# A change to a kernel

A Trainium2 kernel in Tile. Each change is traced through the code before it is run; then its result is given, and at the end why.

## The inputs

From the reference program:

~~~python
kernel_name = 'mk_metaformer_d2_conv_nchw128_67af74'
~~~

The reference program's inputs, by name, type and shape:

~~~text
x: float32 [4, 128, 128, 128]
L0_conv_w_off: float32 [18, 128, 3, 3]
L0_conv_w_conv: float32 [128, 128, 3, 3]
L0_ffn_router_w: float32 [128, 8]
L0_ffn_router_b: float32 [8]
L0_ffn_expert_w: float32 [8, 128, 128]
L0_ffn_expert_b: float32 [8, 128]
L1_conv_alphas: float32 [128, 128]
L1_conv_betas: float32 [128, 128]
L1_ffn_gate_w: float32 [64, 128]
L1_ffn_gate_b: float32 [64]
L1_ffn_weight1: float32 [64, 129, 512]
L1_ffn_weight2: float32 [64, 513, 128]
~~~

## The kernel

This version passes the check below. Parts that the changes do not touch are left out, as marked.

~~~python
from contextlib import ExitStack
import concourse.bass as bass
import concourse.tile as tile
from concourse import mybir
from concourse.masks import make_identity
from concourse._compat import with_exitstack
F32 = mybir.dt.float32
I32 = mybir.dt.int32
U32 = mybir.dt.uint32
AF = mybir.ActivationFunctionType
ALU = mybir.AluOpType
AX = mybir.AxisListType
PSUM = bass.MemoryType.PSUM
DRAM = bass.MemoryType.DRAM
P = 128
NB = 4
NTOK = P * P
E0 = 8
E1 = 64
RUNS = 64
# ... lines 21 to 26 stand in the diff
RB = 8
# ... lines 28 to 33 stand in the diff
FILL = "fill"
DONE = "done"
class InOrder:
    def __init__(self, tc, engine):
        self.tc, self.engine = tc, engine
# ... lines 39 to 43 left out
class Engines:
    def __init__(self, tc):
        nc = tc.nc
        self.tensor, self.vector = InOrder(tc, nc.tensor), InOrder(tc, nc.vector)
        self.scalar, self.gpsimd = InOrder(tc, nc.scalar), InOrder(tc, nc.gpsimd)
        self.sync = InOrder(tc, nc.sync)
class Turns:
    def __init__(self):
        self.slot = 0
        self.hop = 1
# ... lines 54 to 61 stand in the diff
            self.jobs.remove(one)
            return False
        one[2] = what is FILL
        one[1] = self.slot + (0 if one[2] else what)
        return True
    def steps(self):
        for one in self.jobs[:]:
            while one[1] <= self.slot and not one[2]:
                if not self.resume(one):
                    break
# ... lines 72 to 78 stand in the diff
                    return
                self.fill()
                if not self.resume(one):
                    break
def row_groups():
    groups = []
    for g in range(31):
        y, z = 1 + 2 * g, 126 - 2 * g
        groups.append(([y, y + 1, z, z + 1], [3, 2, 1, 0], [(0, y, 2), (2, z, 2)]))
    groups.append(([63, 64, 65, 0], [2, 1, 0, 3], [(0, 63, 3), (3, 0, 1)]))
    return groups
# ... lines 90 to 92 left out
    (_, y, n), (_, z, _) = runs
# ... lines 94 to 102 left out
def metaformer_kernel(
# ... lines 104 to 115 left out
    weight1: bass.AP,
    weight2: bass.AP,
    out: bass.AP,
):
    nc = tc.nc
    out_cm = out.rearrange("b c h w -> b c (h w)")
    const = ctx.enter_context(tc.tile_pool(name="const", bufs=1))
    dram = ctx.enter_context(tc.tile_pool(name="dram", bufs=1, space=DRAM))
    ident = const.tile([P, P], F32, name="ident")
    make_identity(nc, ident)
    eps_c = const.tile([P, 1], F32, name="eps_c")
# ... lines 127 to 169 stand in the diff
        def bank(shape, name):
            return p_x.tile(shape, F32, name=name, tag="bank")
        eng = Engines(tc)
        turns = Turns()
        sums = p_s.tile([P, 4, P], F32, name="sums")
        spread = p_s.tile([P, 2, 4, 4 * TAPS], F32, name="spread")
        class Image:
            def __init__(self, b):
                self.b = b
                self.table = tabs.tile([TW * TC, 2 * P], F32, name=f"table{b}", tag="table")
                self.grid = self.table.rearrange("(i j) e -> i j e", j=TC)
                self.index = pw.tile([P, P, TAPS], I32, name=f"index{b}", tag="index")
                self.weight = {}
                self.xc = {}
                self.z = {}
                self.tails = {}
                self.read = self.normed = self.continued = self.sent = 0
                self.offsets = self.placed = 0
                self.left = 0
            def load(self, t):
                self.xc[t] = pa.tile([P, RB, P], F32, name="xc", tag="xc")
                eng.sync.dma_start(
                    out=self.xc[t], in_=x[self.b, :, t * RB : (t + 1) * RB, :]
                )
            def border(self):
                eng.sync.dma_start(
                    out=self.grid[0:P, 0 : TC : TC - 1, :],
                    in_=zeros.rearrange("p (j e) -> p j e", j=2),
                )
                eng.sync.dma_start(
                    out=self.grid[P:TW, 0 : TC : TC - 1, :],
                    in_=zeros[0:1].rearrange("p (j e) -> p j e", j=2),
                )
        first = Image(0)
        first.load(0)
        first.load(1)
        woff_sb = wts.tile([P, 3, 6 * TAPS], F32, name="woff_sb")
        nc.sync.dma_start(out=woff_sb, in_=w_off)
        wconv_sb = wts.tile([P, TAPS, P], F32, name="wconv_sb")
        nc.sync.dma_start(out=wconv_sb, in_=w_conv)
        rw_sb = wts.tile([P, E0], F32, name="rw_sb")
        nc.sync.dma_start(out=rw_sb, in_=router_w)
        rb_bc = wts.tile([P, E0], F32, name="rb_bc")
        nc.sync.dma_start(out=rb_bc, in_=router_b.unsqueeze(0).to_broadcast([P, E0]))
        ew_sb = wts.tile([P, E0, P], F32, name="ew_sb")
        nc.sync.dma_start(out=ew_sb, in_=expert_w.rearrange("e d c -> d e c"))
        eb_sb = wts.tile([4 * E0, 4, P], F32, name="eb_sb")
        nc.vector.memset(eb_sb, 0.0)
        for s in range(4):
            nc.sync.dma_start(out=eb_sb[s * E0 : (s + 1) * E0, s, :], in_=expert_b)
        zeros = wts.tile([P, 4 * P], F32, name="zeros")
        nc.vector.memset(zeros, 0.0)
        pads = [wts.tile([P, 4, P + 2], F32, name=f"pad{i}") for i in range(3)]
        for pad in pads:
# ... lines 224 to 234 stand in the diff
        for base in (0, -P):
            nc.gpsimd.affine_select(
                out=flip,
                in_=flip,
                compare_op=ALU.not_equal,
# ... lines 240 to 244 left out
        iota_i = pb.tile([P, RUNS * TOPK], I32, name="iota_i", tag="junk", bufs=1)
# ... lines 246 to 249 left out
        by = wts.tile([P, CB, TAPS], F32, name="by")
# ... lines 251 to 259 left out
        def stats_tile(pool, n, tag):
            return pool.tile([P, n, 2], F32, name=f"{tag}_mv", tag=f"{tag}_mv")
        def stats(pool, src, mv, tag):
            st = pool.tile([P, 6], F32, name=f"{tag}_st", tag=f"{tag}_st")
            eng.vector.bn_stats(st, src)
            eng.vector.bn_aggr(mv, st)
        def scales(pool, mv, n, eps, tag):
            r = pool.tile([P, n], F32, name=f"{tag}_rs", tag=f"{tag}_rs")
            eng.scalar.activation(r, mv[:, :, 1], AF.Sqrt, bias=eps)
            yield 1
            eng.vector.reciprocal(r, r)
            nb = pool.tile([P, n], F32, name=f"{tag}_nb", tag=f"{tag}_nb")
            eng.vector.scalar_tensor_tensor(nb, mv[:, :, 0], -1.0, r, ALU.mult, ALU.mult)
            return r, nb
        def normalise(src, dst, n, rn):
            r, nb = rn
            for i in range(n):
                eng.scalar.activation(
                    dst(i), src(i), AF.Identity, bias=nb[:, i : i + 1], scale=r[:, i : i + 1]
                )
        def transposes(src, n, by=None):
            tr = bank([P, n, P], "tr")
# ... lines 282 to 295 left out
        def block(im, t):
            while im.continued < t - 1 or im.sent < t - 1 or im.read < 2 * t:
                yield 1
            last = t == P // RB
# ... lines 300 to 312 left out
            def half(h):
# ... lines 314 to 427 left out
            py = pt.tile([P, CB, TAPS], F32, name="py", tag="py")
# ... lines 429 to 431 left out
            px = pt.tile([P, CB, TAPS], F32, name="px", tag="px")
# ... lines 433 to 458 left out
            def __init__(self, im, number, rows, minus, runs):
                self.im, self.b, self.number = im, im.b, number
                self.rows, self.minus, self.runs = rows, minus, runs
# ... lines 462 to 498 left out
        class Row:
            def __init__(self, group, s):
                self.group, self.s = group, s
                self.y = group.rows[s]
        class Chunk:
            def __init__(self, row, k0):
                self.row, self.k0 = row, k0
                self.shared = k0 > 0
            def gather(self):
                self.g = pg.tile([P, 3, 4, P], F32, name="g", tag="g")
                for i in range(3):
                    k = self.k0 + i
                    eng.gpsimd.indirect_dma_start(
                        out=self.g[:, i].rearrange("p s c -> p (s c)"),
                        out_offset=None,
                        in_=self.row.group.im.table,
                        in_offset=bass.IndirectOffsetOnAxis(
# ... lines 516 to 544 left out
            def moved(self):
                group, s = self.row.group, self.row.s
                if s == 0:
                    group.sT = pb.tile([P, 3, 4, P], F32, name="sT", tag="sT")
                eng.scalar.copy(group.sT[:, :, s, :], self.tr)
                if s == 3:
                    turns.start(group.convolved(self.k0, group.sT))
        exps = []
        def mixed(group):
            b, minus, runs = group.b, group.minus, group.runs
            x1T = pb.tile([P, 4, P], F32, name="x1T", tag="x1T", bufs=3)
            eng.scalar.copy(x1T, sums)
            yield 1
            yield FILL
            tr = transposes(lambda i: x1T[:, i, :], 4)
            yield turns.hop
            x1 = pb.tile([P, 4, P], F32, name="x1", tag="x1", bufs=5)
            eng.scalar.copy(x1, tr)
            yield 1
            mv = stats_tile(pb, 4, "b")
            for s in range(4):
                if s == 2:
                    yield 1
                stats(pb, x1[:, s, :], mv[:, s, :], "b")
            yield FILL
            pl = bank([P, 4, E0], "pl")
# ... lines 571 to 573 left out
            rs = pb.tile([P, 4], F32, name="b_rs", tag="b_rs")
            eng.scalar.activation(rs, mv[:, :, 1], AF.Sqrt, bias=eps_t)
# ... lines 576 to 582 left out
            m8 = pb.tile([P, 4, E0], F32, name="m8", tag="m8")
            i8 = pb.tile([P, 4, E0], U32, name="i8", tag="i8")
            for s in range(4):
                eng.vector.max(out=m8[:, s, :], in_=lg[:, s, :])
            share = pb.tile([P, 4, 2], F32, name="share", tag="share")
# ... lines 588 to 643 left out
            mv = stats_tile(pb, 4, "c")
# ... lines 645 to 665 left out
            rn = yield from scales(pb, mv, 4, eps_c, "c")
# ... lines 667 to 671 left out
            tr = transposes(lambda i: xn1[:, i, :], 4, by=flip)
# ... lines 673 to 685 left out
            mv = stats_tile(pb, 4, "d")
# ... lines 687 to 691 left out
            rn = yield from scales(pb, mv, 4, eps_t, "d")
            for s, rows in runs_of(runs, lambda y, n: x2_cols(b)[:, y * P : (y + n) * P], P):
                eng.sync.dma_start(out=rows, in_=x2[:, s, :].rearrange("p s c -> p (s c)"))
            yield 1
            tn2 = pb.tile([P, 4, P], F32, name="tn2", tag="tn2", bufs=1)
            normalise(lambda i: x2[:, i, :], lambda i: tn2[:, i, :], 4, rn)
            yield 1
            yield FILL
            tr = transposes(lambda i: tn2[:, i, :], 4)
            yield turns.hop
            tn2T = pb.tile([P, 4, P], F32, name="tn2T", tag="tn2T", bufs=1)
# ... lines 703 to 750 stand in the diff
                    iota,
                    place[:, k : k + 1],
                    best_at[p].rearrange("p r k -> p (r k)"),
                    ALU.is_equal,
                    ALU.mult,
                    accum_out=row[:, k : k + 1],
                )
                yield 1
            run, over, whole = small("run"), small("over"), small("whole", dtype=I32)
            def floor_of(n):
# ... lines 761 to 763 left out
                eng.vector.tensor_tensor(over, run, over, ALU.is_gt)
                eng.vector.tensor_tensor(run, run, over, ALU.subtract)
            floor_of((place, 1.0 / TOPK))
            yield 1
            eng.vector.tensor_scalar(over, run, RUNS / 2.0, None, ALU.is_gt)
            eng.vector.scalar_tensor_tensor(over, run, 2.0, over, ALU.mult, ALU.add)
            eng.vector.tensor_scalar(over, over, -1.0, 0.0, ALU.add, ALU.max)
            eng.vector.scalar_tensor_tensor(row, over, float(P), row, ALU.mult, ALU.add)
            yield 1
            floor_of((row, 1.0 / P))
# ... lines 774 to 792 stand in the diff
        images = {0: first}
        first.border()
        turns.start(table_of(first, pitch=5))
        while turns.jobs:
# ... lines 797 to 802 stand in the diff
                    if b in images and images[b].left:
                        raise ValueError("a table is late")
                    group = Group(images[b], number, rows_of, minus, runs)
                    group.begin()
                    four = [Row(group, s) for s in range(4)]
                    for k0 in range(0, TAPS, 3):
                        for row in four:
                            chunk = Chunk(row, k0)
# ... lines 811 to 814 left out
        turns.hop = 2
# ... lines 816 to 818 left out
        while n < total + 3 or turns.jobs:
# ... lines 820 to 826 left out
            if n + 1 < total:
                chunk[n + 1].weighted()
            if 0 <= n - 2 < total:
                chunk[n - 2].moved()
            turns.steps()
            if n >= 0 and n + 3 < total and (n + 3) % 12 == 0:
                chunk[n + 3].row.group.weights((n + 3) // 12 % 2)
            if n + 1 < total and chunk[n + 1].shared:
                chunk[n + 1].weighted_too()
            if 0 <= n < total:
# ... lines 837 to 842 stand in the diff
                chunk.append(next(source))
# ... lines 844 to 1051 stand in the diff
    from concourse.bass_utils import run_bass_kernel_spmd
    w_off = inputs["L0_conv_w_off"].transpose(1, 3, 2, 0).reshape(P, 3, 6 * TAPS)
    w_conv = inputs["L0_conv_w_conv"].transpose(1, 2, 3, 0).reshape(P, TAPS, P)
    given = {
        "x": inputs["x"],
        "w_off": w_off,
        "w_conv": w_conv,
        "router_w": inputs["L0_ffn_router_w"],
        "router_b": inputs["L0_ffn_router_b"],
        "expert_w": inputs["L0_ffn_expert_w"],
# ... lines 1062 to 1070 left out
    for name, a in given.items():
        a = np.ascontiguousarray(a)
        arrays[f"in_{name}"] = a
        args.append(
            nc.dram_tensor(
# ... lines 1076 to 1078 left out
    args.append(nc.dram_tensor("out_0", (NB, P, P, P), F32, kind="ExternalOutput").ap())
# ... lines 1080 to 1083 left out
~~~

## The check

Each version is built for the chip and then run in the instruction-level simulator with its race detector on. The run must end, and the outputs must be finite and agree with the reference within bounds. A version can fail by a data race, a semaphore race, a deadlock, NaN or inf, wrong values, a read of memory that it has not written, or a refusal by the build. The simulator fills memory that was never written with NaN and refuses most reads of bytes that still belong to an earlier tile. Tile gives a tile its slot at its first write; tiles of one tag take their slots in the order in which the code first writes them, while other ready work may be reordered; a deadlock over slots is found when the kernel is built.

## Change 1, to the kernel above

~~~diff
--- before.py
+++ after.py
@@ -21,6 +21,10 @@
 HID = 512
 NJ = HID // P
 TOPK = 8
+KEPT = TOPK // 2
+EC = 4
+NC = E1 // EC
+LATE = NB - 1
 TAPS = 9
 EPS_C = 1e-6
 EPS_T = 1e-5
@@ -28,6 +32,7 @@
 CB = 16
 TW = P + 1
 TC = P + 2
+OWN = 9
 AHEAD = 7
 BANKS = 6
 BLOCK = 64
@@ -54,8 +59,8 @@
         self.routed = 0
         self.jobs = []
         self.filled = {}
-    def start(self, job, wait=0):
-        self.jobs.append([job, self.slot + wait, False])
+    def start(self, job, wait=0, later=False):
+        self.jobs.append([job, self.slot + wait, False, later])
     def resume(self, one):
         what = next(one[0], DONE)
         if what is DONE:
@@ -72,7 +77,7 @@
     def fill(self):
         self.filled[self.slot] = self.filled.get(self.slot, 0) + 1
     def fills(self, spare):
-        for one in self.jobs[:]:
+        for one in sorted(self.jobs, key=lambda one: one[3]):
             while one[2]:
                 taken = sum(self.filled.get(self.slot - i, 0) for i in range(self.hop))
                 if taken + spare >= BANKS or self.filled.get(self.slot, 0) + 2 >= BANKS:
@@ -127,43 +132,25 @@
     nc.vector.memset(eps_c, EPS_C)
     eps_t = const.tile([P, 1], F32, name="eps_t")
     nc.vector.memset(eps_t, EPS_T)
-    x2_d = [dram.tile([2 * NTOK, P], F32, name=f"x2_d{p}") for p in range(NB // 2)]
+    x2_d = [dram.tile([NTOK, P], F32, name=f"x2_d{b}") for b in range(NB)]
     def x2_cols(b):
-        half = x2_d[b // 2][b % 2 * NTOK : (b % 2 + 1) * NTOK, :]
-        return half.rearrange("(x y) c -> x (y c)", y=P)
-    best = [const.tile([P, RUNS, TOPK], F32, name=f"best{p}") for p in range(NB // 2)]
-    best_at = [const.tile([P, RUNS, TOPK], U32, name=f"best_at{p}") for p in range(NB // 2)]
-    token = [const.tile([P, TOPK], F32, name=f"token{p}") for p in range(NB // 2)]
-    index = [const.tile([P, TOPK], I32, name=f"index{p}") for p in range(NB // 2)]
-    val = [const.tile([P, TOPK], F32, name=f"val{p}") for p in range(NB // 2)]
+        return x2_d[b].rearrange("(x y) c -> x (y c)", y=P)
+    best = [const.tile([P, RUNS, TOPK], F32, name=f"best{i}") for i in range(2)]
+    best_at = [const.tile([P, RUNS, TOPK], U32, name=f"best_at{i}") for i in range(2)]
+    nmax = [const.tile([P, P // 4], F32, name=f"nmax{i}") for i in range(2)]
+    esum = [const.tile([P, P // 4], F32, name=f"esum{i}") for i in range(2)]
     iota = const.tile([P, RUNS * TOPK], F32, name="iota")
-    nmax = [const.tile([P, P // 4], F32, name=f"nmax{p}") for p in range(NB // 2)]
-    esum = [const.tile([P, P // 4], F32, name=f"esum{p}") for p in range(NB // 2)]
-    def rstd_of(pool, mv, n, eps, tag):
-        r = pool.tile([P, n], F32, name=f"{tag}_rs", tag=f"{tag}_rs")
-        nc.scalar.activation(r, mv[:, :, 1], AF.Sqrt, bias=eps)
-        nc.vector.reciprocal(r, r)
-        return r
-    def layernorm(pool, src, dst, n, eps, tag):
-        st = pool.tile([P, n, 6], F32, name=f"{tag}_st", tag=f"{tag}_st")
-        mv = pool.tile([P, n, 2], F32, name=f"{tag}_mv", tag=f"{tag}_mv")
-        for i in range(n):
-            nc.vector.bn_stats(st[:, i, :], src(i))
-            nc.vector.bn_aggr(mv[:, i, :], st[:, i, :])
-        r = rstd_of(pool, mv, n, eps, tag)
-        nb = pool.tile([P, n], F32, name=f"{tag}_nb", tag=f"{tag}_nb")
-        nc.vector.scalar_tensor_tensor(nb, mv[:, :, 0], -1.0, r, ALU.mult, ALU.mult)
-        for i in range(n):
-            nc.scalar.activation(
-                dst(i), src(i), AF.Identity, bias=nb[:, i : i + 1], scale=r[:, i : i + 1]
-            )
+    token = [const.tile([P, KEPT], F32, name=f"token{b}") for b in range(NB)]
+    index = [const.tile([P, KEPT], I32, name=f"index{b}") for b in range(NB)]
+    val = [const.tile([P, KEPT], F32, name=f"val{b}") for b in range(NB)]
     with ExitStack() as main:
         wts = main.enter_context(tc.tile_pool(name="wts", bufs=1))
-        pa = main.enter_context(tc.tile_pool(name="pa", bufs=2))
-        pt = main.enter_context(tc.tile_pool(name="pt", bufs=1))
-        pw = main.enter_context(tc.tile_pool(name="pw", bufs=2))
-        pg = main.enter_context(tc.tile_pool(name="pg", bufs=AHEAD))
+        phase_a, sampling = (main.enter_context(ExitStack()) for _ in range(2))
+        pa = phase_a.enter_context(tc.tile_pool(name="pa", bufs=2, side="right"))
+        pt = phase_a.enter_context(tc.tile_pool(name="pt", bufs=1, side="right"))
         pb = main.enter_context(tc.tile_pool(name="pb", bufs=2))
+        pw = sampling.enter_context(tc.tile_pool(name="pw", bufs=2))
+        pg = sampling.enter_context(tc.tile_pool(name="pg", bufs=AHEAD))
         p_x = main.enter_context(tc.tile_pool(name="p_x", bufs=BANKS, space=PSUM))
         p_s = main.enter_context(tc.tile_pool(name="p_s", bufs=1, space=PSUM))
         tabs = main.enter_context(tc.tile_pool(name="tabs", bufs=2, space=DRAM))
@@ -224,11 +211,10 @@
             nc.vector.memset(pad, 0.0)
         aT_sb = wts.tile([P, P], F32, name="aT_sb")
         nc.sync.dma_start(out=aT_sb, in_=alphas)
-        gwT_sb = wts.tile([P, 2, 2 * E1], F32, name="gwT_sb")
-        nc.vector.memset(gwT_sb, 0.0)
+        gwT_sb = wts.tile([P, 2 * E1], F32, name="gwT_sb")
         gb_sb = wts.tile([P, 1], F32, name="gb_sb")
         for h in range(2):
-            nc.sync.dma_start(out=gwT_sb[:, h, h * E1 : (h + 1) * E1], in_=gate_w)
+            nc.sync.dma_start(out=gwT_sb[:, h * E1 : (h + 1) * E1], in_=gate_w)
             nc.sync.dma_start(out=gb_sb[h * E1 : (h + 1) * E1], in_=gate_b.unsqueeze(1))
         flip = wts.tile([P, P], F32, name="flip")
         nc.gpsimd.memset(flip, 0.0)
@@ -703,48 +689,57 @@
             eng.scalar.copy(tn2T, tr)
             yield 1
             yield FILL
-            p, h = divmod(b, 2)
-            half = slice(h * E1, (h + 1) * E1)
+            p = b % 2
             pq = bank([P, 4, P], "pq")
-            eng.tensor.matmul(pq, lhsT=gwT_sb[:, h, :], rhs=tn2T, start=True, stop=True)
+            eng.tensor.matmul(pq, lhsT=gwT_sb, rhs=tn2T, start=True, stop=True)
             yield turns.hop
             if len(exps) > 1:
                 exponentials()
             lq = pb.tile([P, 4, P], F32, name="lq", tag="lq")
-            eng.scalar.activation(lq[half], pq[half], AF.Identity, bias=gb_sb[half])
-            yield 1
-            tops = [best[p][half, (y + 1) // 2, :] for _, y, _ in runs]
+            eng.scalar.activation(lq, pq, AF.Identity, bias=gb_sb)
+            yield 1
+            tops = [best[p][:, (y + 1) // 2, :] for _, y, _ in runs]
             for i, (s, y, n) in enumerate(runs):
-                run = lq[half, s : s + n, :].rearrange("p s c -> p (s c)")
+                run = lq[:, s : s + n, :].rearrange("p s c -> p (s c)")
                 eng.vector.max(out=tops[i], in_=run)
                 eng.vector.max_index(
-                    out=best_at[p][half, (y + 1) // 2, :], in_max=tops[i], in_values=run
+                    out=best_at[p][:, (y + 1) // 2, :], in_max=tops[i], in_values=run
                 )
             g = slice(group.number, group.number + 1)
-            low = nmax[p][half, g]
+            low = nmax[p][:, g]
             eng.vector.tensor_tensor(low, tops[0][:, 0:1], tops[1][:, 0:1], ALU.max)
             eng.vector.tensor_scalar(low, low, -1.0, None, ALU.mult)
-            last = h == 1 and group.number + 1 == len(groups)
-            exps.append((lq[half], low, esum[p][half, g], p if last else None))
+            last = group.number + 1 == len(groups)
+            exps.append((lq, low, esum[p][:, g], b if last else None))
             if turns.routed == NB * len(groups):
                 yield 1
                 exponentials()
         def exponentials():
             while exps:
-                logits, low, total, pair = exps.pop(0)
+                logits, low, total, image = exps.pop(0)
                 eng.scalar.activation(logits, logits, AF.Exp, bias=low, accum_out=total)
-                if pair is not None:
-                    turns.start(chosen(pair), 1)
-        def chosen(p):
-            small = lambda name, n=TOPK, dtype=F32: pb.tile([P, n], dtype, name=name, tag=name, bufs=1)
+                if image is not None:
+                    turns.start(chosen(image), 1)
+        def chosen(b):
+            p = b % 2
+            small = lambda name, n=KEPT, dtype=F32: pb.tile([P, n], dtype, name=name, tag=name, bufs=1)
             found = best[p].rearrange("p r k -> p (r k)")
-            m8, i8 = small("top8"), small("top8_at", dtype=U32)
+            m8, i8 = small("top8", TOPK), small("top8_at", TOPK, U32)
             eng.vector.max(out=m8, in_=found)
             eng.vector.max_index(out=i8, in_max=m8, in_values=found)
             yield 1
-            place, row = small("place"), token[p]
-            eng.vector.tensor_copy(place, i8)
-            for k in range(TOPK):
+            place, row, top = small("place"), token[b], small("top")
+            for h in range(2):
+                half, mine = slice(h * E1, (h + 1) * E1), slice(h * KEPT, (h + 1) * KEPT)
+                eng.vector.tensor_copy(place[half], i8[half, mine])
+                eng.vector.tensor_copy(top[half], m8[half, mine])
+            low = small("low", 1)
+            eng.vector.tensor_scalar(low, m8[:, 0:1], -1.0, None, ALU.mult)
+            yield 1
+            ex, tot = small("ex", P // 4), small("tot", 1)
+            eng.scalar.activation(ex, nmax[p], AF.Exp, scale=-1.0, bias=low)
+            eng.scalar.activation(val[b], top, AF.Exp, bias=low)
+            for k in range(KEPT):
                 junk = pb.tile([P, RUNS * TOPK], F32, name="junk", tag="junk", bufs=1)
                 eng.vector.scalar_tensor_tensor(
                     junk,
@@ -774,19 +769,267 @@
             yield 1
             eng.vector.scalar_tensor_tensor(row, run, -float(P), row, ALU.mult, ALU.add)
             eng.vector.scalar_tensor_tensor(row, row, float(P), run, ALU.mult, ALU.add)
-            eng.vector.tensor_scalar(row[E1:P], row[E1:P], float(NTOK), None, ALU.add)
-            eng.vector.tensor_copy(index[p], row)
-            yield 1
-            low, ex, tot = small("low", 1), small("ex", P // 4), small("tot", 1)
-            eng.vector.tensor_scalar(low, m8[:, 0:1], -1.0, None, ALU.mult)
-            yield 1
-            eng.scalar.activation(ex, nmax[p], AF.Exp, scale=-1.0, bias=low)
-            eng.scalar.activation(val[p], m8, AF.Exp, bias=low)
+            eng.vector.tensor_copy(index[b], row)
             yield 1
             eng.vector.tensor_tensor(ex, ex, esum[p], ALU.mult)
             eng.vector.tensor_reduce(tot, ex, AX.X, ALU.add)
             eng.vector.reciprocal(tot, tot)
-            eng.vector.tensor_scalar(val[p], val[p], tot, None, ALU.mult)
+            eng.vector.tensor_scalar(val[b], val[b], tot, None, ALU.mult)
+            known.add(b)
+        known, pooled = set(), set()
+        class Weights:
+            def __init__(self, room):
+                self.room, self.tiles, self.loaded = room, {}, 0
+            def load(self, upto):
+                while self.loaded < min(upto, 2 * NC):
+                    i = self.loaded
+                    layer, c = divmod(i, NC)
+                    some = slice(c * EC, (c + 1) * EC)
+                    self.tiles[i] = self.room(i)
+                    eng.sync.dma_start(
+                        out=self.tiles[i],
+                        in_=weight2[some, 0:HID, :].rearrange("e (p j) o -> p e (j o)", j=NJ)
+                        if layer
+                        else weight1[some, 0:P, :].rearrange("e d h -> d e h"),
+                    )
+                    self.loaded += 1
+        class Experts:
+            def __init__(self, bs, weights, depth, pace):
+                self.bs, self.weights, self.depth, self.pace = bs, weights, depth, pace
+                m = self.m = len(bs)
+                self.given = late.tile([P, E1 * m + 32], F32, name="given", tag="given", bufs=1)
+                eng.vector.memset(self.given, 0.0)
+                self.units = late.tile([P, NJ, E1 * m + 32], F32, name="units", tag="units", bufs=1)
+                eng.vector.memset(self.units[:, :, E1 * m :], 0.0)
+                self.outT = late.tile([P, m, 2, E1], F32, name="outT", tag="outT", bufs=1)
+                self.tok, self.share, self.done = {}, {}, []
+            def lead(self):
+                return AHEAD + 2 if turns.hop > 1 else 0
+            def start(self):
+                for b in self.bs:
+                    turns.start(self.taken(b), later=True)
+                turns.start(self.network(), later=True)
+            def taken(self, b):
+                while b not in known:
+                    yield 1
+                yield self.lead()
+                tok = self.tok[b] = late.tile([P, KEPT, P], F32, name=f"tok{b}", tag=f"tok{b % LATE}", bufs=1)
+                for k in range(KEPT):
+                    eng.gpsimd.indirect_dma_start(
+                        out=tok[:, k, :],
+                        out_offset=None,
+                        in_=x2_d[b],
+                        in_offset=bass.IndirectOffsetOnAxis(ap=index[b][:, k : k + 1], axis=0),
+                    )
+                if self.lead():
+                    yield 4
+                mv = stats_tile(late, KEPT, "e")
+                for k in range(KEPT):
+                    stats(late, tok[:, k, :], mv[:, k, :], "e")
+                yield 1
+                rn = yield from scales(late, mv, KEPT, eps_t, "e")
+                yield 1
+                tn = late.tile([P, KEPT, P], F32, name="tn", tag="two")
+                normalise(lambda k: tok[:, k, :], lambda k: tn[:, k, :], KEPT, rn)
+                yield 1
+                eng.vector.tensor_tensor(
+                    tn, tn, val[b].unsqueeze(2).to_broadcast([P, KEPT, P]), ALU.mult
+                )
+                sum4 = late.tile([P, P], F32, name="sum4", tag="one")
+                eng.vector.tensor_reduce(sum4, tn.rearrange("p k c -> p c k"), AX.X, ALU.add)
+                yield 1
+                yield FILL
+                pk = bank([P, 2, E1], "pk")
+                eng.tensor.transpose(pk.rearrange("p h e -> p (h e)"), sum4, ident)
+                yield turns.hop
+                z, m = self.bs.index(b), self.m
+                eng.vector.tensor_reduce(
+                    self.given[:, 0 : E1 * m].rearrange("p (e z) -> p e z", z=m)[:, :, z],
+                    pk.rearrange("p h e -> p e h"),
+                    AX.X,
+                    ALU.add,
+                )
+                pooled.add(b)
+                share = self.share[b] = late.tile(
+                    [P, KEPT, P], F32, name=f"share{b}", tag=f"share{b % LATE}", bufs=1
+                )
+                for k in range(KEPT):
+                    wide = late.tile([P, P], F32, name="wide", tag="one")
+                    eng.vector.tensor_copy(wide, token[b][:, k : k + 1].to_broadcast([P, P]))
+                    yield 1
+                    yield FILL
+                    along = bank([P, P], "along")
+                    eng.tensor.transpose(along, wide, ident)
+                    yield turns.hop
+                    same = late.tile([P, P, KEPT], F32, name="same", tag="two")
+                    eng.vector.tensor_tensor(
+                        same,
+                        along.unsqueeze(2).to_broadcast([P, P, KEPT]),
+                        token[b].unsqueeze(1).to_broadcast([P, P, KEPT]),
+                        ALU.is_equal,
+                    )
+                    eng.vector.tensor_tensor(
+                        same, same, val[b].unsqueeze(1).to_broadcast([P, P, KEPT]), ALU.mult
+                    )
+                    eng.vector.tensor_reduce(share[:, k, :], same, AX.X, ALU.add)
+            def network(self):
+                m, weights, done = self.m, self.weights, self.done
+                while not pooled.issuperset(self.bs):
+                    yield 1
+                def first_layer(c):
+                    while c not in weights.tiles:
+                        yield 1
+                    yield FILL
+                    ph = bank([P, HID], "ph")
+                    w1 = weights.tiles.pop(c)
+                    for e in range(EC):
+                        at = m * (c * EC + e)
+                        eng.tensor.matmul(
+                            ph[32 * e : 32 * e + 32, :],
+                            lhsT=self.given[:, at : at + 32],
+                            rhs=w1[:, e, :],
+                            start=True,
+                            stop=True,
+                        )
+                    yield turns.hop
+                    weights.load(c + 1 + self.depth)
+                    hidden = late.tile([P, HID], F32, name="hidden", tag="two")
+                    eng.scalar.copy(hidden, ph)
+                    yield 1
+                    yield FILL
+                    tr = bank([P, NJ, EC, 32], "trh")
+                    for j in range(NJ):
+                        eng.tensor.transpose(
+                            tr[:, j].rearrange("p e z -> p (e z)"),
+                            hidden.rearrange("q (p j) -> q j p", j=NJ)[:, j, :],
+                            ident,
+                        )
+                    yield turns.hop
+                    eng.vector.tensor_tensor(
+                        self.units[:, :, m * c * EC : m * (c + 1) * EC].rearrange(
+                            "p j (e z) -> p j e z", z=m
+                        ),
+                        tr[:, :, :, 0:m],
+                        b1T[:, :, c * EC : (c + 1) * EC].unsqueeze(3).to_broadcast([P, NJ, EC, m]),
+                        ALU.add,
+                    )
+                    done.append(c)
+                def second_layer(c):
+                    while NC + c + 1 not in weights.tiles:
+                        yield 1
+                    yield FILL
+                    po = bank([P, 2, P], "po2")
+                    for i in range(2):
+                        w2 = weights.tiles.pop(NC + c + i)
+                        for j in range(NJ):
+                            for e in range(EC):
+                                at = m * ((c + i) * EC + e)
+                                eng.tensor.matmul(
+                                    po[32 * e : 32 * e + 32, i, :],
+                                    lhsT=self.units[:, j, at : at + 32],
+                                    rhs=w2[:, e, j * P : (j + 1) * P],
+                                    start=(j == 0),
+                                    stop=(j == NJ - 1),
+                                )
+                    yield turns.hop
+                    weights.load(NC + c + 2 + self.depth)
+                    outs = late.tile([P, 2, P], F32, name="outs", tag="one")
+                    eng.scalar.copy(outs, po)
+                    yield 1
+                    yield FILL
+                    pt2 = bank([P, 2, EC, 32], "pt2")
+                    for i in range(2):
+                        eng.tensor.transpose(
+                            pt2[:, i].rearrange("p e z -> p (e z)"), outs[:, i, :], ident
+                        )
+                    yield turns.hop
+                    some = slice(c * EC, (c + 2) * EC)
+                    for h in range(2):
+                        eng.vector.tensor_tensor(
+                            self.outT[:, :, h, some],
+                            pt2[:, :, :, 0:m].rearrange("p i e z -> p z (i e)"),
+                            b2T[:, some].unsqueeze(1).to_broadcast([P, m, 2 * EC]),
+                            ALU.add,
+                        )
+                    done.append(c)
+                for c in range(NC):
+                    turns.start(first_layer(c), later=True)
+                    yield self.pace
+                while len(done) < NC:
+                    yield 1
+                some = self.units[:, :, 0 : E1 * m]
+                eng.scalar.activation(some, some, AF.Gelu)
+                yield 1
+                for c in range(0, NC, 2):
+                    turns.start(second_layer(c), later=True)
+                    yield 2 * self.pace
+                while len(done) < NC + NC // 2:
+                    yield 1
+                for b in self.bs:
+                    turns.start(self.give(b), later=True)
+                    yield self.pace
+                while len(done) < NC + NC // 2 + m:
+                    yield 1
+                tiles = [(b, t) for b in self.bs for t in range(P // RB)]
+                for i in range(self.depth):
+                    turns.start(self.sent(tiles[i :: self.depth]), later=True)
+            def give(self, b):
+                tok, share = self.tok[b], self.share[b]
+                yield FILL
+                px = bank([P, P], "px")
+                eng.tensor.transpose(
+                    px, self.outT[:, self.bs.index(b)].rearrange("p h e -> p (h e)"), ident
+                )
+                yield turns.hop
+                outs = late.tile([P, P], F32, name="outs", tag="one")
+                eng.scalar.copy(outs, px)
+                yield 1
+                yield FILL
+                four = bank([P, KEPT, P], "four")
+                for k in range(KEPT):
+                    eng.tensor.matmul(
+                        four[:, k, :], lhsT=share[:, k, :], rhs=outs, start=True, stop=True
+                    )
+                yield turns.hop
+                eng.vector.tensor_tensor(tok, tok, four, ALU.add)
+                yield self.lead()
+                for k in range(KEPT):
+                    eng.gpsimd.indirect_dma_start(
+                        out=x2_d[b],
+                        out_offset=bass.IndirectOffsetOnAxis(ap=index[b][:, k : k + 1], axis=0),
+                        in_=tok[:, k, :],
+                        in_offset=None,
+                    )
+                if self.lead():
+                    yield 3
+                self.done.append(b)
+            def sent(self, tiles):
+                for b, t in tiles:
+                    io = self.weights.room(t)
+                    xt, ob = io[:, 0:2, :], io[:, 2:4, :]
+                    some = slice(t * RB * P, (t + 1) * RB * P)
+                    eng.sync.dma_start(
+                        out=xt.rearrange("p i c -> p (i c)"), in_=x2_cols(b)[:, some]
+                    )
+                    if self.lead():
+                        yield 3
+                    for g in range(2):
+                        yield FILL
+                        pf = bank([P, HID], "pf")
+                        for i in range(4):
+                            part = slice(i * P, (i + 1) * P)
+                            eng.tensor.transpose(pf[:, part], xt[:, g, part], ident)
+                        yield turns.hop
+                        if g == 0:
+                            eng.scalar.copy(ob[:, g, :], pf)
+                        else:
+                            eng.vector.tensor_copy(ob[:, g, :], pf)
+                    if self.lead():
+                        yield 2
+                    (eng.sync if self.lead() else eng.scalar).dma_start(
+                        out=out_cm[b, :, some], in_=ob.rearrange("p i x -> p (i x)")
+                    )
+                    yield 1
         groups = row_groups()
         slots = len(groups) * 12
         total = NB * slots
@@ -797,6 +1040,24 @@
             turns.steps()
             turns.fills(0)
             turns.slot += 1
+        def biases():
+            for whole, bias, to, n in (
+                (HID, weight1[:, P, :], b1T, NJ),
+                (P, weight2[:, HID, :], b2T.unsqueeze(1), 1),
+            ):
+                rows = late.tile([E1, whole], F32, name="rows", tag="two")
+                eng.sync.dma_start(out=rows, in_=bias)
+                yield 3
+                yield FILL
+                pbt = bank([P, n, E1], "pbt")
+                for j in range(n):
+                    eng.tensor.transpose(
+                        pbt[:, j, :],
+                        rows.rearrange("e (p j) -> e j p", j=n)[:, j, :],
+                        ident[:E1, :E1],
+                    )
+                yield turns.hop
+                eng.vector.tensor_copy(to, pbt)
         def in_turn():
             for b in range(NB):
                 for number, (rows_of, minus, runs) in enumerate(groups):
@@ -837,6 +1098,16 @@
                 chunk[n].summed()
                 turns.fill()
             turns.fills(0)
+            if n == LATE * slots:
+                phase_a.close()
+                late = main.enter_context(tc.tile_pool(name="late", bufs=2, side="right"))
+                b1T = late.tile([P, NJ, E1], F32, name="b1T", tag="b1T", bufs=1)
+                b2T = late.tile([P, E1], F32, name="b2T", tag="b2T", bufs=1)
+                turns.start(biases(), later=True)
+                room = lambda i: late.tile([P, EC, HID], F32, name="w", tag="w")
+                weights = Weights(room)
+                weights.load(2)
+                Experts(range(LATE), weights, 2, 3).start()
             if 0 <= n - 2 < total:
                 chunk[n - 2] = None
             if 0 <= n and len(chunk) < total:
@@ -844,208 +1115,12 @@
             n += 1
             if n == total + 2:
                 turns.hop = 1
-    tail = ctx.enter_context(tc.tile_pool(name="tail", bufs=1))
-    p_t = ctx.enter_context(tc.tile_pool(name="p_t", bufs=3, space=PSUM))
-    def spare(shape, name):
-        return p_t.tile(shape, F32, name=name, tag="spare")
-    poolT = tail.tile([P, E1, 32], F32, name="poolT")
-    nc.vector.memset(poolT, 0.0)
-    b1 = tail.tile([E1, HID], F32, name="b1")
-    nc.scalar.dma_start(out=b1, in_=weight1[:, P, :])
-    b2 = tail.tile([E1, P], F32, name="b2")
-    nc.scalar.dma_start(out=b2, in_=weight2[:, HID, :])
-    b1T = tail.tile([P, E1, NJ], F32, name="b1T")
-    for j in range(NJ):
-        pbt = spare([P, E1], "pbt")
-        nc.tensor.transpose(pbt, b1[:, j * P : (j + 1) * P], ident[:E1, :E1])
-        nc.vector.tensor_copy(b1T[:, :, j], pbt)
-    b2T = tail.tile([P, E1], F32, name="b2T")
-    pbt = spare([P, E1], "pbt")
-    nc.tensor.transpose(pbt, b2, ident[:E1, :E1])
-    nc.vector.tensor_copy(b2T, pbt)
-    class Pair:
-        def tile(self, shape, name, dtype=F32):
-            return tail.tile(shape, dtype, name=f"{name}{self.p}")
-        def __init__(self, p):
-            self.p = p
-            self.token, self.index, self.val = token[p], index[p], val[p]
-            self.tok = self.tile([P, TOPK, P], "tok")
-            for k in range(TOPK):
-                nc.gpsimd.indirect_dma_start(
-                    out=self.tok[:, k, :],
-                    out_offset=None,
-                    in_=x2_d[p],
-                    in_offset=bass.IndirectOffsetOnAxis(ap=self.index[:, k : k + 1], axis=0),
-                )
-        def pool(self):
-            tn = tail.tile([P, TOPK, P], F32, name="tn", tag="tn")
-            layernorm(
-                tail, lambda i: self.tok[:, i, :], lambda i: tn[:, i, :], TOPK, eps_t, f"k{self.p}"
-            )
-            nc.vector.tensor_tensor(
-                tn, tn, self.val.unsqueeze(2).to_broadcast([P, TOPK, P]), ALU.mult
-            )
-            pooled = self.tile([P, P], "pooled")
-            nc.vector.tensor_reduce(pooled, tn.rearrange("p k c -> p c k"), AX.X, ALU.add)
-            pk = spare([P, 2, E1], "pk")
-            nc.tensor.transpose(pk.rearrange("p b e -> p (b e)"), pooled, ident)
-            nc.scalar.copy(
-                poolT[:, :, 2 * self.p : 2 * self.p + 2], pk.rearrange("p b e -> p e b")
-            )
-            self.share = self.tile([P, TOPK, P], "share")
-        def equal(self, k):
-            wide = tail.tile([P, P], F32, name="wide", tag="wide", bufs=2)
-            nc.vector.tensor_copy(wide, self.token[:, k : k + 1].to_broadcast([P, P]))
-            along = spare([P, P], "along")
-            nc.tensor.transpose(along, wide, ident)
-            same = tail.tile([P, P, TOPK], F32, name="same", tag="same", bufs=2)
-            nc.vector.tensor_tensor(
-                same,
-                along.unsqueeze(2).to_broadcast([P, P, TOPK]),
-                self.token.unsqueeze(1).to_broadcast([P, P, TOPK]),
-                ALU.is_equal,
-            )
-            nc.vector.tensor_tensor(
-                same, same, self.val.unsqueeze(1).to_broadcast([P, P, TOPK]), ALU.mult
-            )
-            nc.vector.tensor_reduce(self.share[:, k, :], same, AX.X, ALU.add)
-        def give(self, outT):
-            px = spare([P, P], "px")
-            nc.tensor.transpose(
-                px, outT[:, 2 * self.p : 2 * self.p + 2, :].rearrange("p b e -> p (b e)"), ident
-            )
-            outs = self.tile([P, P], "outs")
-            nc.scalar.copy(outs, px)
-            for h in range(2):
-                four = spare([P, 4, P], "four")
-                for k in range(4):
-                    nc.tensor.matmul(
-                        four[:, k, :],
-                        lhsT=self.share[:, 4 * h + k, :],
-                        rhs=outs,
-                        start=True,
-                        stop=True,
-                    )
-                to = self.tok[:, 4 * h : 4 * h + 4, :]
-                nc.vector.tensor_tensor(to, to, four, ALU.add)
-            for k in range(TOPK):
-                nc.gpsimd.indirect_dma_start(
-                    out=x2_d[self.p],
-                    out_offset=bass.IndirectOffsetOnAxis(ap=self.index[:, k : k + 1], axis=0),
-                    in_=self.tok[:, k, :],
-                    in_offset=None,
-                )
-    pairs = [Pair(p) for p in range(NB // 2)]
-    for pair in pairs:
-        pair.pool()
-    outT = tail.tile([P, NB, E1], F32, name="outT")
-    EC = 4
-    with ExitStack() as ffn:
-        wp = ffn.enter_context(tc.tile_pool(name="wp", bufs=6))
-        fp = ffn.enter_context(tc.tile_pool(name="fp", bufs=2))
-        p_h = ffn.enter_context(tc.tile_pool(name="p_h", bufs=1, space=PSUM))
-        chunks = [slice(c * EC, (c + 1) * EC) for c in range(E1 // EC)]
-        hidden, second, outs = {}, {}, {}
-        units = [fp.tile([P, NJ, EC, 32], F32, name=f"units{i}") for i in range(2)]
-        for u in units:
-            nc.vector.memset(u, 0.0)
-        def first_layer(c):
-            w1 = wp.tile([P, EC, HID], F32, name="w1", tag="w1")
-            nc.sync.dma_start(out=w1, in_=weight1[chunks[c], 0:P, :].rearrange("e d h -> d e h"))
-            second[c] = wp.tile([P, EC, NJ, P], F32, name="w2", tag="w2")
-            for e in range(EC):
-                nc.sync.dma_start(
-                    out=second[c][:, e],
-                    in_=weight2[c * EC + e, 0:HID, :].rearrange("(j p) o -> p j o", p=P),
-                )
-            ph = p_h.tile([P, HID], F32, name="ph", tag="ph", bufs=2)
-            for e in range(EC):
-                nc.tensor.matmul(
-                    ph[32 * e : 32 * e + 32, :],
-                    lhsT=poolT[:, c * EC + e, :],
-                    rhs=w1[:, e, :],
-                    start=True,
-                    stop=True,
-                )
-            hidden[c] = fp.tile([P, HID], F32, name="hidden", tag="hidden")
-            nc.scalar.copy(hidden[c], ph)
-        def transposed(c):
-            h = hidden.pop(c)
-            tr = p_h.tile([P, NJ, EC, 32], F32, name="trh", tag="trh")
-            for j in range(NJ):
-                nc.tensor.transpose(
-                    tr[:, j].rearrange("p e z -> p (e z)"), h[:, j * P : (j + 1) * P], ident
-                )
-            u = units[c % 2][:, :, :, 0:NB]
-            nc.vector.tensor_tensor(
-                u,
-                tr[:, :, :, 0:NB],
-                b1T[:, chunks[c], :]
-                .rearrange("p e j -> p j e")
-                .unsqueeze(3)
-                .to_broadcast([P, NJ, EC, NB]),
-                ALU.add,
-            )
-            nc.scalar.activation(u, u, AF.Gelu)
-        def second_layer(c):
-            u, w2 = units[c % 2], second.pop(c)
-            po = p_h.tile([P, P], F32, name="po2", tag="po2")
-            for j in range(NJ):
-                for e in range(EC):
-                    nc.tensor.matmul(
-                        po[32 * e : 32 * e + 32, :],
-                        lhsT=u[:, j, e, :],
-                        rhs=w2[:, e, j, :],
-                        start=(j == 0),
-                        stop=(j == NJ - 1),
-                    )
-            outs[c] = fp.tile([P, P], F32, name="outs", tag="outs")
-            nc.scalar.copy(outs[c], po)
-        def turned(c):
-            pt2 = p_h.tile([P, EC, 32], F32, name="pt2", tag="pt2")
-            nc.tensor.transpose(pt2.rearrange("p e z -> p (e z)"), outs.pop(c), ident)
-            nc.vector.tensor_tensor(
-                outT[:, :, chunks[c]].rearrange("p b e -> p e b"),
-                pt2[:, :, 0:NB],
-                b2T[:, chunks[c]].unsqueeze(2).to_broadcast([P, EC, NB]),
-                ALU.add,
-            )
-        for c in range(len(chunks) + 3):
-            if c < len(chunks):
-                first_layer(c)
-            if 0 <= c - 1 < len(chunks):
-                transposed(c - 1)
-            if c < len(chunks):
-                pairs[c // TOPK].equal(c % TOPK)
-            if 0 <= c - 2 < len(chunks):
-                second_layer(c - 2)
-            if c >= 3:
-                turned(c - 3)
-    for pair in pairs:
-        pair.give(outT)
-    with ExitStack() as fin:
-        fi = fin.enter_context(tc.tile_pool(name="fin", bufs=4))
-        p_f = fin.enter_context(tc.tile_pool(name="p_f", bufs=4, space=PSUM))
-        for b in range(NB):
-            for t in range(P // RB):
-                xt = fi.tile([P, RB, P], F32, name="xt", tag="xt")
-                nc.sync.dma_start(
-                    out=xt.rearrange("p y c -> p (y c)"),
-                    in_=x2_cols(b)[:, t * RB * P : (t + 1) * RB * P],
-                )
-                ob = fi.tile([P, RB, P], F32, name="ob", tag="ob")
-                for g in range(RB // 4):
-                    pf = p_f.tile([P, 4, P], F32, name="pf", tag="pf")
-                    for i in range(4):
-                        nc.tensor.transpose(pf[:, i, :], xt[:, 4 * g + i, :], ident)
-                    if g % 2 == 0:
-                        nc.vector.tensor_copy(ob[:, 4 * g : 4 * g + 4, :], pf)
-                    else:
-                        nc.scalar.copy(ob[:, 4 * g : 4 * g + 4, :], pf)
-                nc.scalar.dma_start(
-                    out=out_cm[b, :, t * RB * P : (t + 1) * RB * P],
-                    in_=ob.rearrange("p y x -> p (y x)"),
-                )
+                sampling.close()
+                own = main.enter_context(tc.tile_pool(name="own", bufs=OWN))
+                room = lambda i: own.tile([P, EC, HID], F32, name="w", tag="w")
+                weights = Weights(room)
+                weights.load(OWN)
+                Experts(range(LATE, NB), weights, OWN, 1).start()
 def kernel(**inputs):
     import numpy as np
     import concourse.bacc as bacc
~~~

### Trace

1. Hunks in order.
 - Constants: KEPT=4, EC=4, NC=16, LATE=3, OWN=9.
 - `Turns`: a fourth job field `later`; `fills` sorts by it.
 - Storage: `x2_d` becomes one DRAM tile per image. `best`, `best_at`, `nmax`, `esum` go by image parity. `token`, `index`, `val` are [P,4] per image.
 - Pools: `pa`, `pt` move to the right side in `phase_a`; `pw`, `pg` move to `sampling`.
 - Gate: `gwT_sb` is [P,128] with two copies of the gate; `mixed`, `exponentials`, `chosen` use all 128 partitions.
 - New: `Weights`, `Experts`, `biases`; tags "one", "two", "w" with two slots, "given", "units", "outT", `tok*`, `share*` with one; PSUM through "bank".
 - Loop: at n == 1152 `phase_a` closes and `late` opens; at n == total+2 `sampling` closes and `own` opens with nine 8 KiB slots. The old tail is removed.

2. Turns. `resume` uses `one[0..2]`, so the fourth element disturbs nothing. `sorted` makes a copy, so removing a finished job is safe. A `yield 0` from `lead()` sets `one[1] = self.slot`, and `steps` resumes it immediately. Closed.

3. Gate. Does each half hold the same logits? Both `gate_w` DMAs fill columns 0:64 and 64:128, so the matmul gives M=128 and `gb_sb` covers both halves. No memset is needed, because all 128 columns are written. `found` reads 64 runs: y=1,3,..61 gives 1..31, z=126..66 gives 63..33, and the last group gives 32 and 0. All are written.

4. `chosen`. `place[half]` takes `i8[half, mine]`: partitions 0..63 get ranks 0..3 and 64..127 get ranks 4..7. Both starts are legal, and every element of `place` and `top` is written before the loop over four k. `low` is written before both Exp activations. The dropped NTOK offset matches the per-image `x2_d[b]`. Could image 2 overwrite `best[0]` too early? `chosen(0)` starts at the end of image 0, with image 1's 384 chunks in between, and the accesses are tracked. Closed.

5. `taken` and duplicates. Four gathers fill all of `tok`. `sum4` sums four ranks, and the reduce over h joins both halves into `given` at column e*m+z. For `share`, entry [p',k,q] adds val[p',k'] wherever the tokens match; the matmul then sums over all p'. Two partitions with one token compute the same total, so a repeated scatter row carries equal data, whichever writer lands.

6. First layer, m=3. `at = 3*(4c+e)`; c=0 gives 0,3,6,9, c=8 starts at 96, c=15,e=3 gives 189, and 189+32=221 is within 224. `given` was memset, so the extra columns are finite. The outputs fill four 32-partition quadrants, hence all of `ph`. `units` columns 12c to 12c+12 are written, and the tail from 192 was memset. With m=1 the last slice is 63..95 of 96. Do layouts agree? `hidden` is read as (p j), `weight2` is loaded as `"e (p j) o -> p e (j o)"`, and `b1T` is built with the same split. They agree.

7. Second layer. It starts after all sixteen first layers and the Gelu, so the neighbouring columns are written. Both i groups share one bank: does the second start flag spoil the first? By the Trainium skill's PSUM page, a start clears bits over bank × quadrant, not data. Loop i is outermost, so group 0 has ended all four j before group 1 starts; within one i, the e groups lie in different quadrants. Sums survive. `pt2` merges i stride 128 and e stride 32 into eight steps of 32, matching `some`.

8. Weight slots. `load(2)` writes w0, w1. After the matmuls of c=0, `load(3)` writes w2 into w0's slot; c=8 asks for 11, c=15 for 18, which loads w16 and w17. Second layer c=0 needs both, then `load(20)`. Does any load wait for matmuls not yet emitted? Each follows the matmuls that free its slot. With `own`, nine are loaded and c=0 asks for 10: the same pattern. `sent` uses two jobs on two slots, later nine on nine, each holding one tile until its output DMA.

9. Tags "one" and "two". `biases` holds one `rows` for about five slots; `tn0` and `tn1` come after 9+4+ slots, so `rows` has been emitted through its transposes. `tn0` and `tn1` occupy two slots and both are read in the next step. Image 2 must go through `mixed` and `chosen` first, so the wides of images 0 and 1 are likely past. For `hidden`, pace 3 at hop 2: written at s+2, transposed at s+3, next written at s+5. Pace 1 at hop 1: c written s+1, c+1 at s+2, c transposed in the fills of s+2, c+2 written s+3. Two live at most. Could a refused fill add a third? `fills` keeps job order within `later`, so when c's transpose is refused, the later `ph` fills in that slot are refused too. A `same` tile from image 2 or 3 is read completely in its own step, but could stall the vector queue if two hiddens were live. That is a narrow possibility, not shown.

10. Second `Experts`. Its memset of `given` at n=1538 needs the first `given` free. The first network starts on the order of a hundred slots past 1152, its first layer takes 48 more, its second about 48, then three gives; roughly 1400. `units`, `outT`, `tok0`, `share0` are then past their last readers. Margin is ample unless fills starve.

11. Pools. `pw` and `pg` are the last SBUF pools on the left, since `p_x`, `p_s` are PSUM and `tabs` is DRAM; closing them is in stack order. `pa`, `pt` are the only right-hand pools before `late`. Is a `pa` user still pending at 1152? Group creation for image 3 raises if `images[b].left`; it runs ahead of n, and the body of `table_of` is left out. `late` needs about 2×8 KiB + 12 KiB + 6 KiB + 6 KiB + 2 KiB, near 42 KiB; `own` takes 72 KiB after `pg` frees at least 7×6 KiB. The whole total cannot be formed.

12. Output. `io` is [P,4,512]: halves 0:2 are loaded, halves 2:4 receive both `pf` copies, so the DMA reads only written bytes. `sent` starts after m gives were appended to `done`, so its loads follow the scatters on a tracked DRAM tile. PSUM is read only by scalar and vector. In the new code GpSimd only issues DMAs with SBUF and DRAM operands.

13. Weighing. No wrong index, unwritten read or unsafe accumulation was found. The riskiest new access is the shared "two" tag for `hidden` and `same`, closed by the ordered loop `for one in sorted(self.jobs, key=lambda one: one[3])` and the pace arithmetic. What remains is a slot deadlock in a refused-fill moment, then a space refusal. A pass is forecast.

Verdict before the run: it passes the check (chance of passing: 73 in 100).

### Result

The version deadlocked.

~~~text
DeadlockException: Deadlock detected!
Tile w_64734 (needed by I-64735, InstDMACopy from kernel.py::47) is waiting for a slot of tag 'w' (without tag= or offset=, a tile's tag is its name) of pool 'late' (bufs=2); all of that tag's slots are held by w_64382, w_64386.
Tile same_64466 (needed by I-64467, InstTensorTensor from kernel.py::47) is waiting for a slot of tag 'two' of pool 'late' (bufs=2); all of that tag's slots are held by hidden_64384, hidden_64388.
Tile pe_64552 (needed by I-64553, InstMatmult from kernel.py::47) is waiting for a slot of tag 'bank' of pool 'p_x' (bufs=6); all of that tag's slots are held by along_64409, pe_64407, pe_64452, pe_64500, tr_64502, trg_64539.
Tile g_64606 (needed by I-64609, InstDMACopy from kernel.py::47) is waiting for a slot of tag 'g' (without tag= or offset=, a tile's tag is its name) of pool 'pg' (bufs=7); all of that tag's slots are held by g_64248, g_64310, g_64352, g_64413, g_64454, g_64507, g_64556.
If the tiles on a line above must be live at the same time, raise bufs= for their tag or give some of them another tag.
  line 1155, in kernel: with tile.TileContext(nc) as tc:
~~~

## Trying a fix

Step 9 named this stall: `same_64466` needs tag 'two', held by `hidden_64384` and `hidden_64388`, while `pe_64552` waits for banks including `along_64409`, which `same_64466` reads. `pooled.add(b)` starts the network before the share loop ends. Moving it separates them; the printed counts bound other tiles held over fills.

~~~diff
--- before.py
+++ after.py
@@ -850,5 +850,4 @@
                     ALU.add,
                 )
-                pooled.add(b)
                 share = self.share[b] = late.tile(
                     [P, KEPT, P], F32, name=f"share{b}", tag=f"share{b % LATE}", bufs=1
@@ -873,4 +872,5 @@
                     )
                     eng.vector.tensor_reduce(share[:, k, :], same, AX.X, ALU.add)
+                pooled.add(b)
             def network(self):
                 m, weights, done = self.m, self.weights, self.done
@@ -878,5 +878,5 @@
                     yield 1
                 def first_layer(c):
-                    while c not in weights.tiles:
+                    while c not in weights.tiles or len(done) < c - 1:
                         yield 1
                     yield FILL
@@ -916,5 +916,5 @@
                     done.append(c)
                 def second_layer(c):
-                    while NC + c + 1 not in weights.tiles:
+                    while NC + c + 1 not in weights.tiles or len(done) < NC + c // 2 - 1:
                         yield 1
                     yield FILL
@@ -966,5 +966,7 @@
                 while len(done) < NC + NC // 2:
                     yield 1
-                for b in self.bs:
+                for i, b in enumerate(self.bs):
+                    while len(done) < NC + NC // 2 + i - 1:
+                        yield 1
                     turns.start(self.give(b), later=True)
                     yield self.pace
~~~

No `same` or `wide` of the images served is then pending beside `hidden` or `outs`, and at most two of either are live, matching `bufs=2`, so no write waits for a transpose emitted after it. No space is added. The network starts later, so its one-slot tiles are free nearer slot 1538. A fault in the drain or in `sampling` and `own`, hidden so far by the deadlock, is the larger risk. Chance of passing: 72 in 100.

The patched version passed the check.

The pass confirms that the cycle is gone; the patched version was not run on a chip. The patch cures the fault, giving up the overlap of the share loops with the network. No hunk ran alone, so the count waits, which may add more order than needed, are unproven. "bound other tiles held over fills" and "no write waits for a transpose emitted after it" are too wide: nothing printed keeps three `taken` jobs from holding `sum4` or `wide` over a fill at once, on the two slots of tag `"one"`. The cycle also needs the transposes of both `hidden` tiles to stand behind `pe_64552` in TensorE's order. The body of `InOrder` and the code that makes `pe` are left out, so this link is read from the class's name and from the message.

## Why change 1 failed

The deciding rule stands under "The check": tiles of one tag are first written, and so take their slots, in the order in which the code writes them. A write whose free slot depends on a read emitted after it, in a queue that cannot reach that read, never starts.

Before the change `same` and `hidden` had separate tags, in the pools `tail` and `fp`, and PSUM pools other than one shared "bank" served them.

On a chip. The build stops while the instructions are being ordered, so no program exists and nothing reaches a chip.

The trace in hindsight. Step 9 met the place and dropped it: "A `same` tile from image 2 or 3 ... could stall the vector queue if two hiddens were live. That is a narrow possibility, not shown." Two live hiddens are enough to make `same` wait, and the step itself allowed two.

Its spacing, "written at s+2, transposed at s+3, next written at s+5", assumed that every fill is granted at once. `fills` can refuse, and then grant two `ph` in one slot. The printed code showed the rest: `pooled.add(b)` before `for k in range(KEPT)`, a FILL between `hidden` and its transposes, and `along` kept until `same` is written.

Step 13 then closed the tag by the sort, which orders fills but does not put `same` after those transposes. Step 8 has a small slip: c=14 loads w16 and c=15 only w17.

To carry over. When jobs that run side by side share a slot tag, follow each tile from first write to last read and ask whether its release needs something, such as a PSUM bank or a place in an in-order queue, that another job keeps until it gets a slot of that same tag. Pace arithmetic does not settle this where fills may be refused.
